# A change to a kernel

A Trainium2 kernel in raw Bass. Each change is traced through the code before it is run; then its result is given, and at the end why.

## The inputs

From the reference program:

~~~python
kernel_name = 'mk_perceiver_d2_seqx_r4_f1c90a'
~~~

The reference program's inputs, by name, type and shape:

~~~text
x: float32 [8, 64, 512]
ctx_1024: float32 [8, 1601, 256]
mask_BxS2_bf1: bool [8, 1601]
L0_xattn_Wq: float32 [512, 512]
L0_xattn_bq: float32 [512]
L0_xattn_Wk: float32 [256, 512]
L0_xattn_bk: float32 [512]
L0_xattn_Wv: float32 [256, 512]
L0_xattn_bv: float32 [512]
L0_xattn_Wkv_dca: float32 [256, 1024]
L0_xattn_bkv_dca: float32 [1024]
L0_xattn_qn_w: float32 [32]
L0_xattn_qn_b: float32 [32]
L0_xattn_kn_w: float32 [32]
L0_xattn_kn_b: float32 [32]
L0_xattn_kn_dca_w: float32 [32]
L0_xattn_kn_dca_b: float32 [32]
L0_xattn_Wo: float32 [512, 512]
L0_xattn_bo: float32 [512]
L0_attn_W_Q: float32 [16, 128, 512]
L0_attn_W_K: float32 [16, 128, 512]
L0_attn_W_V: float32 [16, 128, 512]
L0_attn_W_O: float32 [16, 512, 128]
L0_ffn_gate_w: float32 [8, 512]
L0_ffn_w_up: float32 [1408, 512]
L0_ffn_w_gate: float32 [1408, 512]
L0_ffn_w_down: float32 [512, 1408]
L0_ffn_up_A: float32 [8, 16, 512]
L0_ffn_up_B: float32 [8, 1408, 16]
L0_ffn_gate_A: float32 [8, 16, 512]
L0_ffn_gate_B: float32 [8, 1408, 16]
L0_ffn_down_A: float32 [8, 16, 1408]
L0_ffn_down_B: float32 [8, 512, 16]
L1_xattn_Wq: float32 [512, 2048]
L1_xattn_Wk: float32 [256, 1024]
L1_xattn_Wv: float32 [256, 1024]
L1_xattn_Wo: float32 [2048, 512]
L1_attn_w_qkv: float32 [2560, 512]
L1_attn_w_o: float32 [512, 2048]
L1_ffn_w_up: float32 [1024, 512]
L1_ffn_w_down: float32 [512, 1024]
~~~

## The kernel

This version passes the check below. Parts that the changes do not touch are left out, as marked.

~~~python
from contextlib import ExitStack
import numpy as np
import concourse.bass as bass
import concourse.mybir as mybir
F32 = mybir.dt.float32
F32R = mybir.dt.float32r
BF16 = mybir.dt.bfloat16
U8 = mybir.dt.uint8
U32 = mybir.dt.uint32
ALU = mybir.AluOpType
ACT = mybir.ActivationFunctionType
AX = mybir.AxisListType
P = 128
B, S, D = 8, 64, 512
T = B * S // P
DC = D // P
KEYS, DKV = 1601, 256
CC = DKV // P
# ... lines 19 to 24 left out
class Stage:
    held = []
    def __init__(self, nc, name):
        self.nc, self.name, self.stack = nc, name, ExitStack()
    def __enter__(self):
        return self
    def __exit__(self, *exc):
        return self.stack.__exit__(*exc)
    def sb(self, name, shape, dt=F32):
        return self.stack.enter_context(self.nc.sbuf_tensor(f"{self.name}_{name}", shape, dt))
    def psum(self):
        return self.stack.enter_context(self.nc.psum_tensor(f"{self.name}_ps", [P, 8, BANK], F32))
    def sem(self, name):
        Stage.held.append(self.nc.alloc_semaphore(f"{self.name}_{name}"))
        return Stage.held[-1]
# ... lines 40 to 53 left out
        self.steps, self.part, self.place, self.counts = steps, None, {}, {}
    def begin(self, part):
        self.part = part
# ... lines 57 to 65 left out
def split(v, hi, lo, exact):
    return v.tensor_tensor(lo, exact, hi.bitcast(F32), ALU.subtract)
def matmul3(pe, out, lhs, rhs, start, stop, **kw):
    pe.matmul(out, lhs[0], rhs[0], start=start, stop=False, **kw)
    pe.matmul(out, lhs[0], rhs[1], start=False, stop=False, **kw)
    return pe.matmul(out, lhs[1], rhs[0], start=False, stop=stop, **kw)
class Link:
    def __init__(self, st, name):
        self.sem, self.n = st.sem(name), 0
# ... lines 75 to 83 left out
    def __init__(self, st, c, ps, banks=(0, 1), transposed=True, apart=False):
        self.c, self.ps, self.banks, self.transposed, self.apart = c, ps, banks, transposed, apart
# ... lines 86 to 134 left out
    def __init__(self, st, c, ps, banks, xT, apart=False):
        super().__init__(st, c, ps, banks, apart=apart)
# ... lines 137 to 182 left out
        loaded = st.sem("loaded")
        with nc.Block() as block:
            @block.sync
            def _(sp):
                sp.dma_start(c.X[:, :, :], x.rearrange("b s d -> (b s) d").rearrange("(t p) d -> p t d", p=P)
                             ).then_inc(loaded, 16)
                sp.dma_start(c.ident[:, :], c.tables["identity"]).then_inc(loaded, 16)
                sp.wait_ge(loaded, 32)
            @block.vector
            def _(v):
                v.memset(c.minus_half[:, :], -0.5)
# ... lines 194 to 198 left out
            def _(sp):
                sp.dma_start(out.rearrange("b s d -> (b s) d").rearrange("(t p) d -> p t d", p=P), c.X[:, :, :]
                             ).then_inc(stored, 16)
                sp.wait_ge(stored, 16)
class SmallSoftmax:
    def __init__(self, st, scale, mask, groups=T, keys=P):
# ... lines 205 to 249 left out
KT = FULL + 1
QK_EPS = 1e-6
SCALE0 = HD0 ** -0.5
TILES = 2 * KT
# ... lines 254 to 269 left out
        ps = st.psum()
# ... lines 271 to 277 left out
        wo, bo = c.xn, st.sb("bo", [P, D])
        wo_loaded = st.sem("wo_loaded")
# ... lines 280 to 322 left out
        projected = st.sem("projected")
# ... lines 324 to 342 left out
            def _(sp):
                def load(sem, dst, src):
                    sp.dma_start(dst, src).then_inc(sem, 16)
                load(loaded_wq, wq[:, :, :], d["L0_xattn_Wq"].rearrange("(c p) n -> p c n", p=P))
                load(loaded_bq, bq[:, :], row(d["L0_xattn_bq"]).partition_broadcast(P))
                load(loaded_w, wraw[0][:, :, :], d["L0_xattn_Wk"].rearrange("(c p) n -> p c n", p=P))
                load(loaded_w, wraw[1][:, :, :], d["L0_xattn_Wv"].rearrange("(c p) n -> p c n", p=P))
                load(loaded_w, braw[:, 0:D], row(d["L0_xattn_bk"]).partition_broadcast(P))
                load(loaded_w, braw[:, D:2 * D], row(d["L0_xattn_bv"]).partition_broadcast(P))
                for b in range(B):
                    load(loaded_side, yside[b * DCA:(b + 1) * DCA, :], d["ctx_1024"][b, MAIN0:KEYS, :])
                load(loaded_side, wside[:, :, :], d["L0_xattn_Wkv_dca"].rearrange("(c p) n -> p c n", p=P))
                load(loaded_side, bside[:, :], row(d["L0_xattn_bkv_dca"][0:D]).partition_broadcast(P))
                for j in range(4):
                    rows = slice(32 * j, 32 * j + 32)
                    for tile, w, bias in ((qn, d["L0_xattn_qn_w"], d["L0_xattn_qn_b"]), (kn, d["L0_xattn_kn_w"], d["L0_xattn_kn_b"]),
                                          (sn, d["L0_xattn_kn_dca_w"], d["L0_xattn_kn_dca_b"])):
                        for i, a in enumerate((w, bias)):
                            sp.dma_start(tile[rows, i:i + 1], a.rearrange("(p a) -> p a", a=1)).then_inc(loaded_m, 16)
                sp.dma_start(mask[:, :], c.tables["side_mask"]).then_inc(loaded_mask, 16)
                load_context(sp, d["ctx_1024"][0])
# ... lines 364 to 576 left out
def x0_main_attention(nc, c, d, ps, qT, wkv, bk, kn, ctxT, y, load_context, y_loaded, load_output):
    with Stage(nc, "x0b") as st:
# ... lines 579 to 584 left out
        yT = [st.sb(f"yT{i}", [P, CC, MAIN0 + 1], F32R) for i in range(2)]
# ... lines 586 to 639 left out
        k_done, sq_done, w_made, w_done, rstd_done = (st.sem("k_done"), st.sem("sq_done"), st.sem("w_made"),
                                                      st.sem("w_done"), st.sem("rstd_done"))
        w_kept, w_turned = st.sem("w_kept"), st.sem("w_turned")
        v_done, q_placed = st.sem("v_done"), st.sem("q_placed")
        begun, scored, kept, max_done = st.sem("begun"), st.sem("scored"), st.sem("kept"), st.sem("max_done")
# ... lines 645 to 661 left out
        with nc.Block() as block:
            @block.sync
            def _(sp):
                for b in range(1, B):
                    sp.wait_ge(y_done, 8 * b)
                    load_context(sp, d["ctx_1024"][b])
                load_output(sp)
# ... lines 669 to 847 left out
                steps(lambda e: deviations(0, e[1], e[2]) if e[0] == "T" else None, step)
            @block.vector
            def _(v):
# ... lines 851 to 867 left out
                def take(seq, e):
                    bank, nth = place[seq, e]
                    if e[0] == "Y":
# ... lines 871 to 873 left out
                        hi, lo = (a[:, ch, t0 * P:t0 * P + n] for a in yT)
# ... lines 875 to 1048 left out
def x0_output(nc, c, d, ps, ctxT, wo, bo, wo_loaded):
    with Stage(nc, "x0c") as st:
        projected, biased = st.sem("projected"), st.sem("biased")
        with nc.Block() as block:
            @block.tensor
            def _(pe):
                pe.wait_ge(wo_loaded, 32)
                for t in range(T):
                    for g in range(HG0):
                        mm = pe.matmul(ps[:, t, :], ctxT[:, g, t * P:(t + 1) * P], wo[:, g, :],
                                       start=(g == 0), stop=(g == HG0 - 1))
                    mm.then_inc(projected, 1)
            @block.vector
            def _(v):
                v.wait_ge(wo_loaded, 32)
                for t in range(T):
                    v.tensor_tensor(c.X[:, t, :], c.X[:, t, :], bo[:, :], ALU.add).then_inc(biased, 1)
                for t in range(T):
                    v.wait_ge(biased, t + 1)
                    v.wait_ge(projected, t + 1)
                    v.tensor_tensor(c.X[:, t, :], c.X[:, t, :], ps[:, t, :], ALU.add)
HA, HDA = 16, 128
def self_attention_0(nc, c, d):
    with Stage(nc, "a0") as st:
        ps = st.psum()
        wn = [[st.sb(f"wn{u}{k}", [P, D]) for k in range(3)] for u in range(2)]
        won = [st.sb(f"won{u}", [P, DC, P]) for u in range(2)]
        split_pair = lambda name, shape: [st.sb(f"{name}{i}", shape, F32R) for i in ("hi", "lo")]
# ... lines 1077 to 1080 left out
        zT = [split_pair(f"zT{u}", [P, 2, T // 2, P]) for u in range(2)]
# ... lines 1082 to 1094 left out
        z_hi, z_done = st.sem("z_hi"), st.sem("z_done")
        projected, apart = st.sem("projected"), st.sem("apart")
# ... lines 1097 to 1113 left out
        for part in ("prologue", "body", "last"):
# ... lines 1115 to 1138 left out
        with nc.Block() as block:
            @block.sync
            def _(sp):
                def load_qkv(u, h):
                    for k, w in enumerate(sources):
                        sp.dma_start(wn[u][k][:, :], w[h].rearrange("a e d -> (a e) d")).then_inc(wn_loaded[u], 16)
                def load_out(u, h):
                    sp.dma_start(won[u][:, :, :], d["L0_attn_W_O"][h].rearrange("a (t p) e -> p (a t) e", p=P)
                                 ).then_inc(won_loaded[u], 16)
                for u in range(2):
                    load_qkv(u, slice(u, u + 1))
                    load_out(u, slice(u, u + 1))
                    sp.dma_start(causal[S * u:S * u + S, :], c.tables["causal"][S * u:S * u + S, S * u:S * u + S]
                                 ).then_inc(mask_loaded, 16)
                with sp.Fori(0, HA // 2 - 1) as i:
                    for u in range(2):
                        sp.wait_ge(wT_done, 3 * (2 * i + u) + 3)
                        load_qkv(u, bass.ds(2 * i + u + 2, 1))
                        sp.wait_ge(wo_done, 2 * i + u + 1)
                        load_out(u, bass.ds(2 * i + u + 2, 1))
            @block.gpsimd
            def _(g):
                ln.gpsimd(g)
            @block.tensor
            def _(pe):
                pe.sem_inc(sm.probs_flipped, 2)
                pe.sem_inc(sm.masked, 2)
                def body(part, i, first):
                    for off, op, k in plan(part):
# ... lines 1168 to 1209 left out
                        if op == "F":
                            pe.wait_ge(sm.probs_ready, h + 1)
                            tiles = sm.probs[u][:, :, :].rearrange("p t k -> p (t k)")
# ... lines 1213 to 1242 left out
            def _(act):
                def body(part, i, first):
                    for off, op, k in plan(part):
# ... lines 1246 to 1254 left out
                        if op == "W":
                            hi = wvT[0][:, :, u, :] if k == 2 else wT[u][k][0][:, :, :]
# ... lines 1257 to 1278 left out
            def _(v):
# ... lines 1280 to 1284 left out
                def body(part, i, first):
                    for off, op, k in plan(part):
# ... lines 1287 to 1298 left out
                        if op in "WG":
                            src, done = wait_full(v, part, i, (off, op, k))
                            src = src.rearrange("p (j e) -> p j e", j=DC)
                            if op == "W":
                                v.wait_ge(wT_hi, 3 * h + (k + 1))
                                hi, lo = [a[:, :, u, :] for a in wvT] if k == 2 else [a[:, :, :] for a in wT[u][k]]
                            else:
                                v.wait_ge(wo_hi, h + 1)
                                hi, lo = [a[:, :].rearrange("p (j e) -> p j e", j=DC) for a in woT[u]]
# ... lines 1308 to 1324 left out
        ps = st.psum()
# ... lines 1326 to 1332 left out
def ffn_routing(nc, c, d, ps, cb, mk, a0, ad, bdT):
    with Stage(nc, "fr") as st:
# ... lines 1335 to 1345 left out
        pair = st.sb("pair", [P, 2, T, 2])
# ... lines 1347 to 1350 left out
        loaded, loaded_b = st.sem("loaded"), st.sem("loaded_b")
# ... lines 1352 to 1361 left out
            def _(sp):
                for dst, src in ((gw[:, :], d["L0_ffn_gate_w"]), (pick[:, :, :], c.tables["pick"]), (expert[:, :], c.tables["expert"]),
                                 (an[0][:, :], d["L0_ffn_up_A"].rearrange("e r d -> (e r) d")),
                                 (an[1][:, :], d["L0_ffn_gate_A"].rearrange("e r d -> (e r) d"))):
                    sp.dma_start(dst, src).then_inc(loaded, 16)
                for t in range(DC):
                    sp.dma_start(bdn[:, t, :].rearrange("p (e r) -> p e r", e=E),
                                 d["L0_ffn_down_B"][:, t * P:(t + 1) * P, :].rearrange("e p r -> p e r")
                                 ).then_inc(loaded_b, 16)
            @block.gpsimd
            def _(g):
                ln.gpsimd(g)
# ... lines 1374 to 1416 left out
            def _(act):
                act.wait_ge(gw_flipped, 1)
                act.activation(gwT[:, :, :], ps[:, 2, 0:DC * E].rearrange("p (j e) -> p j e", j=DC), ACT.Copy
                               ).then_inc(gw_done, 1)
                for k in range(2):
                    act.wait_ge(an_flipped, k + 1)
                    act.activation(aT[k][:, :, :].rearrange("p j e -> p (j e)"), ps[:, 3 + k, :], ACT.Copy
                                   ).then_inc(aT_done, 1)
                act.wait_ge(bd_flipped, 1)
                act.activation(bdT[:, :], ps[:, 5, :], ACT.Copy).then_inc(bd_flipped, 1)
                ln.scalar(act)
                act.wait_ge(exp_in, 1)
                act.activation(pairT[:, 0, :], pairT[:, 0, :], ACT.Exp).then_inc(exp_out, 1)
# ... lines 1430 to 1467 left out
def ffn_hidden(nc, c, d, ps, cb, mk, a0, ad, bdT):
    with Stage(nc, "fh") as st:
        split_pair = lambda name, shape: [st.sb(f"{name}{i}", shape, F32R) for i in ("hi", "lo")]
# ... lines 1471 to 1482 left out
        both = [st.sb(f"both{u}", [P, B * S]) for u in range(2)]
# ... lines 1484 to 1486 left out
        loaded = [st.sem(f"loaded{u}") for u in range(2)]
        loaded_d = [st.sem(f"loaded_d{u}") for u in range(2)]
        x_hi, x_done = st.sem("x_hi"), st.sem("x_done")
        w_hi, w_done = st.sem("w_hi"), st.sem("w_done")
# ... lines 1491 to 1496 left out
        projected = st.sem("projected")
# ... lines 1498 to 1502 left out
        U, G, LOW = ps[:, 2, :], ps[:, 3, :], (ps[:, 4, :], ps[:, 5, :])
# ... lines 1504 to 1516 left out
        for part in ("prologue", "body", "last"):
# ... lines 1518 to 1541 left out
        with nc.Block() as block:
# ... lines 1543 to 1570 left out
            def _(pe):
# ... lines 1572 to 1575 left out
                def body(part, i, first):
                    for off, op, k in plan(part):
# ... lines 1578 to 1592 left out
                        if op in "UG":
# ... lines 1594 to 1601 left out
                            if k == 0 and m == 0:
                                pe.wait_ge(w_done, 3 * h + 3)
# ... lines 1604 to 1613 left out
                for t in range(T):
# ... lines 1615 to 1621 left out
                    pe.matmul(bank, low[0][:, cols], bdT[:, :], start=False, stop=True).then_inc(projected, 1)
            @block.scalar
            def _(act):
# ... lines 1625 to 1631 left out
                def body(part, i, first):
                    for off, op, k in plan(part):
# ... lines 1634 to 1636 left out
                        if op == "w":
                            act.activation(wT[u][k][0][:, :], src, ACT.Copy).then_inc(w_hi, 1)
                        if op == "l":
                            act.activation(adT[u][:, :], src[:, 2 * P:3 * P], ACT.Copy).then_inc(w_hi, 1)
                            act.activation(bT[u][0][:, :], src[:, 0:2 * P], ACT.Copy).then_inc(w_hi, 1)
# ... lines 1642 to 1650 left out
            def _(g_):
                def body(part, i, first):
                    for off, op, k in plan(part):
                        u, h = (off + 1) % 2, first + off
                        if op == "G" and k == 1:
                            hi, lo = (a[:, bass.ds(h, 1), :].rearrange("p a n -> p (a n)") for a in mixed)
                            g_.wait_ge(both_done, h + 1)
                            g_.sem_inc(apart, 1)
                            g_.tensor_copy(hi, both[u][:, :]).then_inc(mixed_hi, 1)
                            g_.wait_ge(mixed_hi, h + 1)
                            g_.sem_inc(apart, 1)
                            split(g_, hi, lo, both[u][:, :]).then_inc(mixed_done, 1)
                steps(g_, body)
            @block.vector
            def _(v):
# ... lines 1666 to 1670 left out
                for n, (exact, (hi, lo)) in enumerate(parts):
                    v.wait_ge(x_hi, n + 1)
                    split(v, hi, lo, exact).then_inc(x_done, 1)
                v.wait_ge(x_done, DC + 4)
                def body(part, i, first):
                    for off, op, k in plan(part):
                        u, h = (off + 1) % 2, first + off
                        if op in "wld":
                            src, done = wait_full(v, part, i, (off, op.upper(), k))
                            if op == "d":
                                v.wait_ge(wd_hi, h + 1)
                                hi, lo = (a[:, bass.ds(h, 1), :].rearrange("p a n -> p (a n)") for a in wdT)
                            elif op == "w":
                                v.wait_ge(w_hi, 4 * h + (k + 1))
                                hi, lo = (a[:, :] for a in wT[u][k])
                            else:
                                v.wait_ge(w_hi, 4 * h + 4)
                                hi, lo = (a[:, :] for a in bT[u])
                            split(v, hi, lo, src[:, 0:2 * P] if op == "l" else src).then_inc(done, 1)
                            wait_copied(v, part, i, (off, op.upper(), k))
                            v.sem_inc(wd_done if op == "d" else w_done, 1)
                        if op == "G":
                            v.wait_ge(silu_done, 2 * h + k + 3)
                            v.wait_ge(g_ready, 2 * h + k + 1)
                            v.tensor_tensor(prod[k], silu[k], G, ALU.mult).then_inc(prod_done, 1)
                            v.wait_ge(prod_done, 2 * h + k + 3)
                            v.tensor_tensor(ch[u][k], prod[k], cb[k][:, :], ALU.mult).then_inc(ch_done, 1)
                            if k == 1:
# ... lines 1699 to 1702 left out
                                v.tensor_tensor(both[u][:, :], ch[u][0], ch[u][1], ALU.add
# ... lines 1704 to 1710 left out
                v.tensor_tensor(low[0][:, :], low[0][:, :], low[1][:, :], ALU.add).then_inc(low_done, 1)
                for t in range(T):
                    v.wait_ge(projected, t + 1)
                    v.tensor_tensor(c.X[:, t, :], c.X[:, t, :], ps[:, (2, 3, 6, 7)[t], :], ALU.add)
H1, HD1, KV1 = 16, 128, 8
PAIRS1 = H1 // 2
# ... lines 1717 to 1722 stand in the diff
        qz = st.sb("qz", [P, H1, B * S])
        wkT = st.sb("wkT", [P, KV1, CC * P])
        y = st.sb("y", [P, KT, DKV])
# ... lines 1726 to 1728 left out
        def load_context(sp, row, j):
            t0, n = QUADS1[j]
            if n > 1:
                sp.dma_start(y[:, t0:t0 + n, :], row[t0 * P:(t0 + n) * P].rearrange("(t p) n -> p t n", p=P)
                             ).then_inc(y_loaded[j], 16)
            else:
# ... lines 1735 to 1741 stand in the diff
        wq = st.sb("wq", [P, DC, H1 * HD1])
        w2 = [st.sb(f"wq{i}", [P, DC, H1 * HD1], F32R) for i in ("hi", "lo")]
        xT = [st.sb(f"xT{i}", [P, DC, B * S], F32R) for i in ("hi", "lo")]
        ln = NormSplit(st, c, ps, (0, 1, 6, 7), xT)
        wk = st.sb("wk", [P, CC, KV1 * HD1])
        w_hi, w_done, first_done = st.sem("w_hi"), st.sem("w_done"), st.sem("first_done")
        wq_loaded, wk_loaded = [st.sem(f"wq_loaded{i}") for i in range(PARTS)], st.sem("wk_loaded")
        mask_cleared = st.sem("mask_cleared")
        part = lambda i: slice(i * H1 * HD1 // PARTS, (i + 1) * H1 * HD1 // PARTS)
        flips = [Bank(st, ps, 2 + i, 0) for i in range(2)]
        q_banks = [Bank(st, ps, 4 + i, 0) for i in range(2)]
        with nc.Block() as block:
            @block.sync
            def _(sp):
                for i in range(PARTS):
                    sp.dma_start(wq[:, :, part(i)], d["L1_xattn_Wq"][:, part(i)].rearrange("(c p) n -> p c n", p=P)
                                 ).then_inc(wq_loaded[i], 16)
                    if i == 0:
                        sp.dma_start(wk[:, :, :], d["L1_xattn_Wk"].rearrange("(c p) n -> p c n", p=P)).then_inc(wk_loaded, 16)
                for j in range(len(QUADS1)):
                    load_context(sp, d["ctx_1024"][0], j)
                sp.wait_ge(mask_cleared, 1)
                for b in range(B):
                    keys = d["mask_BxS2_bf1"][b:b + 1, :]
                    sp.dma_start(mask8[KT * b:KT * b + FULL, :], keys[:, 0:FULL * P].rearrange("a (t p) -> (a t) p", p=P)
                                 ).then_inc(mask_loaded, 16)
                    sp.dma_start(mask8[KT * b + FULL:KT * b + KT, 0:TAIL1], keys[:, FULL * P:KEYS]).then_inc(mask_loaded, 16)
            @block.gpsimd
            def _(g):
                ln.gpsimd(g)
                g.wait_ge(w_hi, 1)
                split(g, w2[0][:, :, part(0)], w2[1][:, :, part(0)], wq[:, :, part(0)]).then_inc(first_done, 1)
                g.memset(mask8[:, :], 0).then_inc(mask_cleared, 1)
            @block.tensor
            def _(pe):
# ... lines 1777 to 1786 left out
                for h in range(H1):
# ... lines 1788 to 1790 left out
                    else:
                        pe.wait_ge(w_done, h // 2)
                    for j in range(DC):
                        mm = matmul3(pe, out, [a[:, j, h * P:(h + 1) * P] for a in w2], [a[:, j, :] for a in xT],
# ... lines 1795 to 1797 left out
            def _(act):
                for bank in (*flips, *q_banks):
                    act.sem_inc(bank.free, 1)
                def high(i):
                    act.wait_ge(wq_loaded[i], 16)
                    act.activation(w2[0][:, :, part(i)], wq[:, :, part(i)], ACT.Copy).then_inc(w_hi, 1)
                high(0)
                ln.scalar(act)
                high(1)
                for f in range(KV1 // 2):
                    src = flips[f % 2].wait_full(act, 0, f // 2)
                    act.activation(wkT[:, 2 * f:2 * f + 2, :].rearrange("p m n -> p (m n)"), src, ACT.Copy
                                   ).then_inc(flips[f % 2].free, 1)
                for h in range(H1):
                    if h % 2 == 0 and h < H1 - 4:
                        high(h // 2 + 2)
                    src = q_banks[h % 2].wait_full(act, 0, h // 2)
                    act.activation(qz[:, h, :], src, ACT.Copy).then_inc(q_banks[h % 2].free, 1)
            @block.vector
            def _(v):
                ln.vector(v)
                ln.vector_low(v)
                for i in range(1, PARTS):
                    v.wait_ge(w_hi, i + 1)
                    split(v, w2[0][:, :, part(i)], w2[1][:, :, part(i)], wq[:, :, part(i)]).then_inc(w_done, 1)
def x1_attention(nc, c, d, ps, qz, wkT, y, mask8, load_context, y_loaded, mask_loaded):
    with Stage(nc, "x1b") as st:
        LIFE, LAG_SUB, LAG_HI, LAG_LO, LAG_PV = 17, 14, 15, 16, 17
        SLOTS = LIFE + 1
        COLS = H1 * S // 2
        yv = [st.sb(f"yv{i}", [P, KT, DKV], F32R) for i in range(2)]
        yT = [st.sb(f"yT{i}", [P, CC, KEYS], F32R) for i in range(2)]
        qy = [st.sb(f"qy{i}", [P, CC, H1 * S], F32R) for i in range(2)]
        ring = st.sb("ring", [P, SLOTS, COLS])
        p2 = [st.sb(f"p{i}", [P, 4, COLS], F32R) for i in ("hi", "lo")]
        out_sb = st.sb("out_sb", [P, CC, COLS])
        py = st.sb("py", [P, CC, COLS])
        maskT = st.sb("maskT", [P, KT * B])
        keymask = st.sb("keymask", [P, KT])
        rowmax = st.sb("rowmax", [P, 2, 4])
        inverse = st.sb("inverse", [P, 2, 4])
        wv = c.xn[:, :, :].rearrange("p t n -> p (t n)").rearrange("p (k n) -> p k n", k=CC)
# ... lines 1840 to 1845 stand in the diff
        HERE = {1: ("Y", 2, 0), 3: ("Y", 2, 1), 5: ("Y", 3, 0), 6: ("Y", 3, 1), 7: ("Q", 1, 0), 8: ("Q", 1, 1)}
# ... lines 1847 to 1852 stand in the diff
            if n in AHEAD and part != "last":
                return 1, AHEAD[n], PIECES + list(AHEAD).index(n)
            return None
        def piece_parts(kind, i, ch):
            if kind == "Q":
                return [a[:, ch, COLS * i:COLS * (i + 1)] for a in qy]
            t0, n = QUADS1[i]
            return [a[:, ch, t0 * P:t0 * P + (n * P if n > 1 else TAIL1)] for a in yT]
# ... lines 1861 to 1865 left out
        piece_full, piece_hi, piece_done = st.sem("piece_full"), st.sem("piece_hi"), st.sem("piece_done")
        yv_hi, yv_done = st.sem("yv_hi"), st.sem("yv_done")
        scored, max_done, kept = st.sem("scored"), st.sem("max_done"), st.sem("kept")
        shifted, exp_done, summed = st.sem("shifted"), st.sem("exp_done"), st.sem("summed")
        p_hi, p_done, pv_done = st.sem("p_hi"), st.sem("p_done"), st.sem("pv_done")
        max_flipped, rowmax_done = st.sem("max_flipped"), st.sem("rowmax_done")
# ... lines 1872 to 1877 stand in the diff
            for n in range(TILES):
                step("first", 0, 0, n)
# ... lines 1880 to 1883 left out
            for n in range(TILES + 22):
                step("last", B - 1, (B - 1) % 2, n)
        with nc.Block() as block:
            @block.sync
            def _(sp):
                sp.dma_start(wv, d["L1_xattn_Wv"].rearrange("(c p) n -> p c n", p=P)).then_inc(wv_loaded, 16)
                with sp.Fori(0, B - 1) as b:
                    sp.wait_ge(piece_done, PIECES * b + (PIECES - 2))
# ... lines 1892 to 1897 stand in the diff
                    out = ps[:, YQ_BANK + ch, :]
                    if not (isinstance(number, int) and number < 2):
                        pe.wait_ge(piece_done, number - 1)
# ... lines 1901 to 1907 left out
                    else:
                        for h in range(4 * i, 4 * i + 4):
                            mm = pe.matmul(out[:, (h % 4) * P:(h % 4 + 1) * P], wkT[:, h, ch * P:(ch + 1) * P],
                                           qz[:, 2 * h:2 * h + 2, bass.ds(seq * S, S)], start=True, stop=True)
# ... lines 1912 to 1915 left out
                pe.transpose(ps[:, X_BANK, 0:KT * B], mask_rows[0:KT * B, :], c.ident[0:KT * B, 0:KT * B]
                             ).then_inc(mask_flipped, 1)
# ... lines 1918 to 1923 stand in the diff
                        pe.wait_ge(rowmax_done, 2 * seq + f + 1)
                        if not (part == "first" and f == 0):
# ... lines 1926 to 1931 left out
                    if f is not None:
                        pe.wait_ge(summed, (KT - 1) * (2 * seq + f + 1))
                        pe.wait_ge(rowmax_done, 2 * B if part == "last" and f == 1 else 2 * seq + f + 2)
# ... lines 1935 to 1944 left out
                    if n < TILES:
# ... lines 1946 to 1948 left out
                        if needed:
                            pe.wait_ge(piece_done, PIECES * seq + needed)
                        if not (part == "first" and n < 2):
                            pe.wait_ge(kept, TILES * seq + (n - 1))
                        for ch in range(CC):
                            mm = matmul3(pe, ps[0:m, S_BANK + n % 2, :], [a[:, ch, kt * P:kt * P + m] for a in yT],
                                         [a[:, ch, COLS * half:COLS * (half + 1)] for a in qy],
# ... lines 1956 to 1958 left out
                    if f is not None:
                        pe.wait_ge(max_done, (KT - 1) * (2 * seq + f + 1))
                        pe.wait_ge(out_done, 2 * seq + f + 1)
# ... lines 1962 to 1965 left out
                    if t is not None:
# ... lines 1967 to 1969 left out
                        if half == 0:
                            pe.wait_ge(yv_done, KT * (seq if t >= 0 else seq - 1) + (kt + 1))
# ... lines 1972 to 1977 left out
                        mm.then_inc(pv_done, 1)
                    made = piece_at(part, n)
# ... lines 1980 to 1985 stand in the diff
                        if part == "first":
                            pe.wait_ge(wv_loaded, 16)
                        for i in range(4):
                            pair = 4 * (f % 2) + i
                            for ch in range(CC):
                                mm = pe.matmul(ps[:, X_BANK, i * P:(i + 1) * P], wv[:, ch, pair * P:(pair + 1) * P],
# ... lines 1992 to 1997 stand in the diff
                    t = lagged(part, n, LAG_SUB)
                    if t is not None and t % KT:
# ... lines 2000 to 2002 left out
                        if kt == 1:
                            g_.wait_ge(sum_flipped, 2 * seq + t // KT + 1)
                            old = ring[0:m, key_slot(par, t - 1, LIFE), :]
                        else:
                            g_.wait_ge(summed, (KT - 1) * (2 * seq + t // KT) + (kt - 1))
                        g_.wait_ge(exp_done, TILES * seq + (t + 1))
                        g_.sem_inc(apart, 1)
                        g_.tensor_tensor(total[half][0:m, :], old, src, ALU.add).then_inc(summed, 1)
                    kt = n - SPLIT_FROM
                    if 0 <= kt < KT:
                        m = size(kt)
# ... lines 2014 to 2019 stand in the diff
                v.wait_ge(mask_loaded, 2 * B * 16)
                v.tensor_scalar(mask_rows[0:KT * B, :], mask8[:, :], 1.0, BIG, ALU.subtract, ALU.mult).then_inc(mask_ready, 1)
                v.wait_ge(mask_flipped, 1)
                v.tensor_copy(maskT[:, :], ps[:, X_BANK, 0:KT * B]).then_inc(ready, 1)
                def low_piece(kind, i, ch, number):
                    hi, lo = piece_parts(kind, i, ch)
                    v.wait_ge(piece_hi, number + 1)
                    split(v, hi, lo, ps[:, YQ_BANK + ch, 0:piece_width(kind, i)]).then_inc(piece_done, 1)
                for number, (kind, i, ch) in enumerate(AHEAD.values()):
                    low_piece(kind, i, ch, number)
                def step(part, seq, par, n):
                    t = lagged(part, n, LAG_LO)
                    if t is not None:
# ... lines 2033 to 2035 left out
                        split(v, p2[0][0:m, slot, :], p2[1][0:m, slot, :], ring[0:m, key_slot(par, t, LIFE), :]
                              ).then_inc(p_done, 1)
                    t = lagged(part, n, LAG_SUB)
                    if t is not None:
# ... lines 2040 to 2043 left out
                        v.wait_ge(kept, TILES * seq + (t + 1))
                        v.tensor_tensor(slot, slot, ps[0:m, M_BANK, :], ALU.subtract).then_inc(shifted, 1)
                    f = half_at(part, n, 28)
                    if f is not None:
                        inv = inverse[:, f % 2, :]
                        v.wait_ge(sum_flipped, 2 * seq + f + 3)
                        v.tensor_reduce(inv, four(ps[:, X_BANK, :]), AX.X, ALU.add).then_inc(rowsum_done, 1)
# ... lines 2051 to 2056 left out
                    if made:
                        low_piece(*made[1], PIECES * seq + made[2])
                    if n < TILES and n % KT:
# ... lines 2060 to 2062 left out
                        if kt == 1:
                            v.wait_ge(kept, TILES * seq + n)
# ... lines 2065 to 2070 left out
                        v.scalar_tensor_tensor(run[half][0:m, :], ps[0:m, S_BANK + n % 2, :], keymask[0:m, kt:kt + 1],
                                               old, ALU.add, ALU.max).then_inc(max_done, 1)
                    f = half_at(part, n, 13)
                    if f is not None:
                        v.wait_ge(max_flipped, 2 * seq + f + 1)
                        v.tensor_reduce(rowmax[:, f % 2, :], four(ps[:, X_BANK, :]), AX.X, ALU.max).then_inc(rowmax_done, 1)
                    f = half_at(part, n, 30)
                    if f is not None:
                        v.wait_ge(sum_spread, 2 * seq + f + 1)
                        v.wait_ge(out_full, 2 * seq + f + 1)
# ... lines 2081 to 2093 stand in the diff
                act.wait_ge(ready, 1)
                set_keymask(slice(0, KT))
                for number, (kind, i, ch) in enumerate(AHEAD.values()):
                    high_piece(kind, i, ch, number)
                def step(part, seq, par, n):
# ... lines 2099 to 2106 left out
                    if made:
                        high_piece(*made[1], PIECES * seq + made[2])
# ... lines 2109 to 2123 left out
                    if n < TILES:
# ... lines 2125 to 2136 left out
                        act.activation(ring[0:m, key_slot(par, n, LIFE), :], ps[0:m, S_BANK + n % 2, :], ACT.Identity,
                                       bias=keymask[0:m, kt:kt + 1]).then_inc(kept, 1)
                    if n == TILES - 1 and part != "last":
                        act.wait_ge(max_done, (KT - 1) * (2 * seq + 2))
                        act.wait_ge(kept, TILES * seq + TILES)
# ... lines 2142 to 2151 left out
                    f = half_at(part, n, 34)
                    if f is not None:
                        act.wait_ge(out_full, 2 * seq + f + 2)
# ... lines 2155 to 2209 stand in the diff
    with Stage(nc, "a1") as st:
        ps = st.psum()
        split_pair = lambda name, shape: [st.sb(f"{name}{i}", shape, F32R) for i in ("hi", "lo")]
# ... lines 2213 to 2215 left out
        wT = [split_pair(f"wT{u}", [P, DC * P]) for u in range(2)]
        woT = [split_pair(f"woT{u}", [P, D]) for u in range(2)]
        wkT = split_pair("wkT", [P, DC, 2, HDR])
        wvT = st.sb("wvT", [P, DC, HDR])
        xT = split_pair("xT", [P, DC, B * S])
        zT = [split_pair(f"zT{u}", [P, 2, T // 2, P]) for u in range(2)]
# ... lines 2222 to 2240 left out
        z_hi, z_done = st.sem("z_hi"), st.sem("z_done")
# ... lines 2242 to 2246 left out
        projected = st.sem("projected")
        full = [st.sem(f"full{i}") for i in range(4)]
        free = [st.sem(f"free{i}") for i in range(4)]
        def window(off, text):
            return [(off + {"W": 1, "Q": 1, "A": 1, "F": -1, "V": -1, "O": -2}.get(w[0], 0), w[0], int(w[1:] or 0))
                    for w in text.split()]
        HEAD = "W R0 F0 F1 O G S Q N V C"
        INNER = "W R0 F0 F1 O G S Q N V"
        TAIL = "W R0 A0 F0 F1 O G A1 S"
        PAIRS = KVR * PAIRSR
        STEPS = KVR - 1
        def plan(part):
            if part == "prologue":
                return (window(1, "A0 L A1 W X") + window(2, "B") + window(1, "Q") + window(2, "R1 W R0 G S C Q N")
                        + window(3, "W R0 F0 F1 G S Q N V"))
# ... lines 2262 to 2267 left out
        for part in ("prologue", "body", "last"):
# ... lines 2269 to 2296 left out
        with nc.Block() as block:
# ... lines 2298 to 2336 left out
            def _(g_):
                ln.gpsimd(g_)
                g_.wait_ge(tables_loaded, 80)
                def body(part, i, first):
                    for off, op, k in plan(part):
                        if op != "R":
                            continue
                        n = rotation_no(part, i, off, k)
                        src = plain[2 if k else off % 2]
                        g_.wait_ge(plain_done, n + 1)
                        first_query = k == 0 and (off + 2) % PAIRSR == 0
                        g_.wait_ge(rotated, n if first_query else n + 1)
                        g_.sem_inc(apart, 1)
                        g_.tensor_tensor(straight[k][:, :], src[:, :], cosine[:, :], ALU.mult).then_inc(straight_done, 1)
                steps(g_, body)
                gpsimd_after(g_)
            @block.tensor
            def _(pe):
                pe.sem_inc(sm.probs_flipped, 2)
                pe.sem_inc(sm.masked, 2)
                def body(part, i, first):
                    for off, op, k in plan(part):
# ... lines 2359 to 2432 left out
                        if op == "V":
                            used = [sched.find(part, i, name)[0] for name in fills(off, op, k)]
# ... lines 2435 to 2464 left out
            def _(act):
                def body(part, i, first):
                    for off, op, k in plan(part):
# ... lines 2468 to 2489 left out
                        if op == "A":
                            both = src[:, 0:DC * HDR].rearrange("p (j n) -> p j n", n=HDR)
# ... lines 2492 to 2510 left out
            def _(v):
# ... lines 2512 to 2515 left out
                def body(part, i, first):
                    for off, op, k in plan(part):
# ... lines 2518 to 2537 left out
                        if op == "A":
                            if k == 0:
                                src, done = wait_full(v, part, i, (off, op, k))
                                v.wait_ge(kv_hi, 2 * g + 2)
                                both = src[:, 0:DC * HDR].rearrange("p (j n) -> p j n", n=HDR)
# ... lines 2543 to 2570 left out
def self_attention_1_and_ffn(nc, c, d):
    with Stage(nc, "fw") as st:
# ... lines 2573 to 2577 left out
        loaded, hada_loaded = [st.sem(f"loaded{k}") for k in range(2)], st.sem("hada_loaded")
# ... lines 2579 to 2601 left out
def ternary_ffn(nc, c, d, wn, signed, wsum, loaded, signs_done, sums_done, low):
    with Stage(nc, "tf") as st:
        ps = st.psum()
# ... lines 2605 to 2610 left out
        xT = [st.sb(f"xT{i}", [P, DC, B * S], F32R) for i in ("hi", "lo")]
# ... lines 2612 to 2615 left out
        hT = [st.sb(f"hT{i}", [P, 8, P], F32R) for i in ("hi", "lo")]
# ... lines 2617 to 2628 left out
        both = lambda ap: ap.rearrange("p a n -> p (a n)")
# ... lines 2630 to 2635 left out
            def _(g):
                ln.gpsimd(g)
                for t in range(T):
                    rows = slice(t * P, (t + 1) * P)
                    g.wait_ge(x_hi, t + 1)
                    split(g, xT[0][:, :, rows], xT[1][:, :, rows], c.xT[:, :, rows]).then_inc(x_done, 1)
# ... lines 2642 to 2852 left out
        self.X = sb("X", [P, T, D])
# ... lines 2854 to 2888 left out
~~~

## The check

Each version is built for the chip and then run in the instruction-level simulator with its race detector on. The run must end, and the outputs must be finite and agree with the reference within bounds. A version can fail by a data race, a semaphore race, a deadlock, NaN or inf, wrong values, a read of memory that it has not written, or a refusal by the build. The simulator fills memory that was never written with NaN and refuses most reads of bytes that still belong to an earlier tile.

## Change 1, to the kernel above

~~~diff
--- before.py
+++ after.py
@@ -1717,6 +1717,8 @@
 SCALE1 = HD1 ** -0.5
 TAIL1 = KEYS - FULL * P
 QUADS1 = [(0, 4), (4, 4), (8, 4), (FULL, 1)]
+OUT_PAIR = 2
+OUT_BANKS = (0, 1, 5, 6)
 def cross_attention_1(nc, c, d):
     with Stage(nc, "x1") as st:
         ps = st.psum()
@@ -1735,7 +1737,6 @@
                 sp.dma_start(y[0:TAIL1, FULL, :], row[FULL * P:KEYS]).then_inc(y_loaded[j], 16)
         x1_queries(nc, c, d, ps, qz, wkT, mask8, load_context, mask_loaded)
         x1_attention(nc, c, d, ps, qz, wkT, y, mask8, load_context, y_loaded, mask_loaded)
-        x1_output(nc, c, d, ps, qz)
 def x1_queries(nc, c, d, ps, qz, wkT, mask8, load_context, mask_loaded):
     PARTS = H1 // 2
     with Stage(nc, "x1a") as st:
@@ -1840,6 +1841,11 @@
         run = [c.xT[:, f, :] for f in range(2)]
         total = [c.xT[:, 2 + f, :] for f in range(2)]
         mask_rows = ring[:, 0, 0:P]
+        pair = lambda ap: ap.rearrange("p (h n) -> p h n", h=OUT_PAIR)
+        tiles = OUT_PAIR * D // DKV
+        wo = [pair(y[:, tiles * i:tiles * (i + 1), :].rearrange("p t n -> p (t n)")) for i in range(3)]
+        w2 = [[pair(a[:, 0, 0:OUT_PAIR * D]) for a in both] for both in (qy, yT)]
+        z2 = [[pair(a[:, 1, 0:OUT_PAIR * B * S]) for a in both] for both in (qy, yT)]
         S_BANK, O_BANK, M_BANK, YQ_BANK, X_BANK = 0, 2, 4, 5, 7
         size = lambda kt: P if kt < FULL else TAIL1
         four = lambda ap: ap.rearrange("p (t n) -> p t n", t=4)
@@ -1847,6 +1853,7 @@
         AHEAD = {14: ("Q", 0, 0), 16: ("Q", 0, 1), 19: ("Y", 0, 0), 20: ("Y", 0, 1), 21: ("Y", 1, 0), 22: ("Y", 1, 1)}
         PIECES = len(HERE) + len(AHEAD)
         SPLIT_FROM = 5
+        W_AT, Z_AT, NEXT_AT = TILES + 1, TILES + 10, TILES + 17
         def piece_at(part, n):
             if n in HERE:
                 return 0, HERE[n], len(AHEAD) + list(HERE).index(n)
@@ -1872,6 +1879,10 @@
         max_spread = st.sem("max_spread")
         sum_flipped, rowsum_done = st.sem("sum_flipped"), st.sem("rowsum_done")
         sum_spread, out_kept = st.sem("sum_spread"), st.sem("out_kept")
+        wo_loaded = [st.sem(f"wo_loaded{i}") for i in range(H1 // OUT_PAIR)]
+        w_hi, w_done, z_hi, z_done = st.sem("w_hi"), st.sem("w_done"), st.sem("z_hi"), st.sem("z_done")
+        w_first, z_first = st.sem("w_first"), st.sem("z_first")
+        used, projected = st.sem("used"), st.sem("projected")
         normed, out_full, out_done = st.sem("normed"), st.sem("out_full"), st.sem("out_done")
         apart = st.sem("apart")
         def steps(eng, step):
@@ -1892,6 +1903,15 @@
                     for j in range(len(QUADS1)):
                         sp.wait_ge(yv_done, KT * b + (min(4 * j + 4, KT)))
                         load_context(sp, d["ctx_1024"][bass.ds(b + 1, 1)].rearrange("a k n -> (a k) n"), j)
+                sp.wait_ge(piece_done, PIECES * B)
+                sp.wait_ge(yv_done, KT * B)
+                for i in range(H1 // OUT_PAIR):
+                    if i == len(wo):
+                        sp.wait_ge(w_first, 1)
+                    elif i > len(wo):
+                        sp.wait_ge(w_done, i - len(wo))
+                    sp.dma_start(wo[i % len(wo)], d["L1_xattn_Wo"][i * OUT_PAIR * P:(i + 1) * OUT_PAIR * P, :]
+                                 .rearrange("(h p) n -> p h n", p=P)).then_inc(wo_loaded[i], 16)
             @block.tensor
             def _(pe):
                 def make_piece(seq, kind, i, ch, number):
@@ -1918,6 +1938,24 @@
                 pe.wait_ge(ready, 1)
                 for number, (kind, i, ch) in enumerate(AHEAD.values()):
                     make_piece(0, kind, i, ch, number)
+                def make_output(i):
+                    if i:
+                        pe.wait_ge(w_done, i)
+                        pe.wait_ge(z_done, i)
+                    else:
+                        pe.wait_ge(w_first, 1)
+                        pe.wait_ge(z_first, 1)
+                        pe.wait_ge(kept, TILES * B)
+                    last = i == H1 // OUT_PAIR - 1
+                    for t in range(T):
+                        for j in range(OUT_PAIR):
+                            mm = matmul3(pe, ps[:, OUT_BANKS[t], :], [a[:, j, t * P:(t + 1) * P] for a in z2[i % 2]],
+                                         [a[:, j, :] for a in w2[i % 2]], start=(i == 0 and j == 0),
+                                         stop=(last and j == OUT_PAIR - 1))
+                        if last:
+                            mm.then_inc(projected, 1)
+                    if not last:
+                        mm.then_inc(used, 1)
                 def step(part, seq, par, n):
                     f = half_at(part, n, 14)
                     if f is not None:
@@ -1980,6 +2018,8 @@
                     if made:
                         ahead, (kind, i, ch), number = made
                         make_piece(seq + ahead, kind, i, ch, PIECES * seq + number)
+                    if part == "last" and n == TILES + 19:
+                        make_output(0)
                     f = half_at(part, n, 33)
                     if f is not None:
                         pe.wait_ge(normed, 2 * (2 * seq + f) + 2)
@@ -1992,6 +2032,8 @@
                                                py[:, ch, i * P:(i + 1) * P], start=(ch == 0), stop=(ch == CC - 1))
                         mm.then_inc(out_full, 1)
                 steps(pe, step)
+                for i in range(1, H1 // OUT_PAIR):
+                    make_output(i)
             @block.gpsimd
             def _(g_):
                 def step(part, seq, par, n):
@@ -2014,6 +2056,12 @@
                         hi, lo = (a[0:m, kt, :] for a in yv)
                         g_.wait_ge(yv_hi, KT * seq + (kt + 1))
                         split(g_, hi, lo, y[0:m, kt, :]).then_inc(yv_done, 1)
+                    if part == "last" and n == W_AT:
+                        g_.wait_ge(w_hi, 1)
+                        split(g_, *w2[0], wo[0]).then_inc(w_first, 1)
+                    if part == "last" and n == TILES + 16:
+                        g_.wait_ge(z_hi, 1)
+                        split(g_, *z2[0], qz[:, 0:OUT_PAIR, :]).then_inc(z_first, 1)
                 steps(g_, step)
             @block.vector
             def _(v):
@@ -2081,13 +2129,30 @@
                         for ch in range(CC):
                             v.wait_ge(out_kept, 2 * (2 * seq + f) + (ch + 1))
                             v.tensor_tensor(py[:, ch, :], out_sb[:, ch, :], ps[:, X_BANK, :], ALU.mult).then_inc(normed, 1)
+                    if part == "last" and n == NEXT_AT:
+                        low_parts(1)
+                def low_parts(i):
+                    v.wait_ge(z_hi, i + 1)
+                    split(v, *z2[i % 2], qz[:, OUT_PAIR * i:OUT_PAIR * (i + 1), :]).then_inc(z_done, 1)
+                    v.wait_ge(w_hi, i + 1)
+                    split(v, *w2[i % 2], wo[i % len(wo)]).then_inc(w_done, 1)
                 steps(v, step)
+                for i in range(2, H1 // OUT_PAIR):
+                    low_parts(i)
+                for t in range(T):
+                    v.wait_ge(projected, t + 1)
+                    v.tensor_tensor(c.X[:, t, :], c.X[:, t, :], ps[:, OUT_BANKS[t], :], ALU.add)
             @block.scalar
             def _(act):
                 def high_piece(kind, i, ch, number):
                     act.wait_ge(piece_full, number + 1)
                     act.activation(piece_parts(kind, i, ch)[0], ps[:, YQ_BANK + ch, 0:piece_width(kind, i)], ACT.Copy
                                    ).then_inc(piece_hi, 1)
+                def high_weights(i):
+                    act.wait_ge(wo_loaded[i], 16)
+                    act.activation(w2[i % 2][0], wo[i % len(wo)], ACT.Copy).then_inc(w_hi, 1)
+                def high_rows(i):
+                    act.activation(z2[i % 2][0], qz[:, OUT_PAIR * i:OUT_PAIR * (i + 1), :], ACT.Copy).then_inc(z_hi, 1)
                 def set_keymask(b):
                     act.activation(keymask[:, :], maskT[:, b], ACT.Copy).then_inc(keymask_set, 1)
                 act.sem_inc(out_done, 2)
@@ -2155,55 +2220,20 @@
                         heads = slice(8 * (f % 2), 8 * (f % 2) + 8)
                         act.activation(qz[:, heads, bass.ds((seq if f >= 0 else seq - 1) * S, S)],
                                        ps[:, X_BANK, :].rearrange("p (h s) -> p h s", s=S), ACT.Copy).then_inc(out_done, 1)
+                    if part == "last" and n == W_AT:
+                        high_weights(0)
+                    if part == "last" and n == Z_AT:
+                        act.wait_ge(out_done, 2 * B + 1)
+                        high_rows(0)
+                    if part == "last" and n == NEXT_AT:
+                        high_rows(1)
+                        high_weights(1)
                 steps(act, step)
-def x1_output(nc, c, d, ps, zT):
-    with Stage(nc, "x1c") as st:
-        G = 2
-        split_pair = lambda name, shape: [st.sb(f"{name}{i}", shape, F32R) for i in ("hi", "lo")]
-        wo = [st.sb(f"wo{i}", [P, G, D]) for i in range(H1 // G)]
-        w2 = [split_pair(f"w{u}", [P, G, D]) for u in range(2)]
-        z2 = [split_pair(f"z{u}", [P, G, B * S]) for u in range(2)]
-        loaded, projected = [st.sem(f"loaded{i}") for i in range(H1 // G)], st.sem("projected")
-        w_hi, z_hi, w_done, z_done = st.sem("w_hi"), st.sem("z_hi"), st.sem("w_done"), st.sem("z_done")
-        used = st.sem("used")
-        with nc.Block() as block:
-            @block.sync
-            def _(sp):
-                for i in range(H1 // G):
-                    sp.dma_start(wo[i][:, :, :], d["L1_xattn_Wo"][i * G * P:(i + 1) * G * P, :]
-                                 .rearrange("(h p) n -> p h n", p=P)).then_inc(loaded[i], 16)
-            @block.tensor
-            def _(pe):
-                for i in range(H1 // G):
-                    pe.wait_ge(w_done, i + 1)
-                    pe.wait_ge(z_done, i + 1)
-                    for t in range(T):
-                        for j in range(G):
-                            h = G * i + j
-                            mm = matmul3(pe, ps[:, t, :], [a[:, j, t * P:(t + 1) * P] for a in z2[i % 2]],
-                                         [a[:, j, :] for a in w2[i % 2]], start=(h == 0), stop=(h == H1 - 1))
-                        if i == H1 // G - 1:
-                            mm.then_inc(projected, 1)
-                    if i < H1 // G - 1:
-                        mm.then_inc(used, 1)
-            @block.scalar
-            def _(act):
-                for i in range(H1 // G):
-                    if i >= 2:
-                        act.wait_ge(used, i - 1)
-                    act.activation(z2[i % 2][0][:, :, :], zT[:, G * i:G * i + G, :], ACT.Copy).then_inc(z_hi, 1)
-                    act.wait_ge(loaded[i], 16)
-                    act.activation(w2[i % 2][0][:, :, :], wo[i][:, :, :], ACT.Copy).then_inc(w_hi, 1)
-            @block.vector
-            def _(v):
-                for i in range(H1 // G):
-                    v.wait_ge(z_hi, i + 1)
-                    split(v, z2[i % 2][0][:, :, :], z2[i % 2][1][:, :, :], zT[:, G * i:G * i + G, :]).then_inc(z_done, 1)
-                    v.wait_ge(w_hi, i + 1)
-                    split(v, w2[i % 2][0][:, :, :], w2[i % 2][1][:, :, :], wo[i][:, :, :]).then_inc(w_done, 1)
-                for t in range(T):
-                    v.wait_ge(projected, t + 1)
-                    v.tensor_tensor(c.X[:, t, :], c.X[:, t, :], ps[:, t, :], ALU.add)
+                act.wait_ge(out_done, 2 * B + 2)
+                for i in range(2, H1 // OUT_PAIR):
+                    act.wait_ge(used, i - 1)
+                    high_rows(i)
+                    high_weights(i)
 HR, KVR, HDR = 32, 4, 64
 PAIRSR = HR // KVR // 2
 def self_attention_1(nc, c, d, load_after, gpsimd_after, scalar_after):
~~~

### Trace

1. Hunks in order.
   - Constants: `OUT_PAIR = 2`, `OUT_BANKS = (0, 1, 5, 6)`.
   - The call of `x1_output` goes.
   - Views: `wo` (three, over `y`), and `w2` and `z2` (channels 0 and 1 of `qy` and `yT`).
   - `W_AT, Z_AT, NEXT_AT` = 27, 36, 43, with TILES = 26.
   - 16 semaphores: eight `wo_loaded`, then `w_hi, w_done, z_hi, z_done, w_first, z_first, used, projected`.
   - sync: eight weight loads after the loop.
   - tensor: `make_output`, pair 0 at n = 45, pairs 1 to 7 after the steps.
   - gpsimd: low parts of pair 0 at n = 27 and 42.
   - vector: `low_parts(1)` at n = 43, 2 to 7 afterwards, then the four adds into `c.X`.
   - scalar: high parts at n = 27, 36 and 43, the rest afterwards. The body of `x1_output` goes.

2. Shapes. KEYS = 1601 and P = 128 give FULL = 12, KT = 13, TAIL1 = 65. `tiles` = 2·512/256 = 4, so `wo[0..2]` take y tiles 0-3, 4-7 and 8-11 of 13; each view is [128, 2, 512]. `qy` rows have 1024 elements and `yT` rows 1601, so `a[:, 0, 0:1024]` and `a[:, 1, 0:1024]` fit. `B * S` = 512, so `z2` is [128, 2, 512], matching `qz[:, 2i:2i+2, :]`. The DMA source `(h p) n -> p h n` is [128, 2, 512]. `pair` is rebound in the tensor `step` (`pair = 4 * (f % 2) + i`), but only as a local there; the lambda is used only when the views are made.

3. Are the contents of `y` dead when sync overwrites them? y is read for pieces on the tensor engine, and for yv by the scalar and gpsimd engines. Pieces per batch are 12; the total is 6 + 8·6 + 7·6 = 96, since `part != "last"` bars AHEAD in the last part. `sp.wait_ge(piece_done, PIECES * B)` asks for exactly 96. `yv_done` reaches 13·8 = 104 at gpsimd n = 17, and 104 is asked. Each gpsimd split waits `yv_hi`, so the scalar reads precede it. Both counts are reachable before any new wait on those engines, which start at n = 27. Closed.

4. Weight ring.
   - Loads 0, 1, 2 go to `wo[0..2]` freely.
   - Load 3 goes to `wo[0]` after `w_first` 1; gpsimd read `wo[0]` for that, having waited `w_hi` 1, so the scalar read is done too.
   - Load 4 waits `w_done` 1, which `low_parts(1)` on `wo[1]` gives.
   - Load 5 waits 2 (`low_parts(2)`, `wo[2]`), load 6 waits 3 (`wo[0]`), load 7 waits 4 (`wo[1]`).
   Each wait names the previous tenant. Every load has its own semaphore, so the Trainium skill's warning about two DMAs in flight on one semaphore does not apply.

5. Can the scalar write into `qy` at n = 27 meet a score matmul? Scores end at n = 25. The scalar engine's `kept` at n = 25 reads that score's bank, so its wait for that score must precede it; the wait line itself is left out. The write comes two steps later on the same engine. For `yT` the write comes at n = 43. The lo writes by gpsimd and vector wait `w_hi` or `z_hi`, so they inherit that order. Nothing else reads `qy` or `yT` late: the PV matmuls use `yv` and `p2`.

6. Are the rows of `qz` finished when they are copied? `act.sem_inc(out_done, 2)` starts the count. After seven batches it is 16, and half 0 of batch 7 at n = 34 makes it 17 = 2·8 + 1, which is what `act.wait_ge(out_done, 2 * B + 1)` at n = 36 asks. That half writes heads 0 to 7; pairs 0 and 1 read heads 0 to 3. Half 1 at n = 47 writes heads 8 to 15, disjoint from the reads at 36 to 43. Its count is 18, awaited before pairs 2 to 7. Vector and gpsimd read `qz` after `z_hi`, hence after the same waits.

7. PSUM. `make_output(0)` at n = 45 starts groups in banks 0, 1, 5, 6.
   - Banks 0 and 1: scalar reads close with `pe.wait_ge(kept, TILES * B)` = 208. Vector max reads close with the tensor engine's `max_done` wait of 12·(2·7 + 1 + 1) = 192, met in the last part before n = 45.
   - Banks 5 and 6: the readers finish at `piece_done` 96, which sync awaited before load 0, which leads to `w_hi`, then `w_first`, on which the tensor engine waits.
   - Work at n = 46 and 47 uses bank 7 (`X_BANK`), so the groups left open elsewhere are not touched. The skill's PSUM page says a first matmul's clear covers its own 2 KiB bank only.
   `start` is true only for i = 0, j = 0, once per bank; the last stop is at i = 7, j = 1.

8. Double buffer.
   - Pair 2 overwrites `w2[0], z2[0]` after `used` 1, from `make_output(0)`. That matmul waited `w_first` and `z_first`, so gpsimd's reads are over.
   - Pair 3 waits `used` 2, from `make_output(1)`, which waited `w_done` 1 and `z_done` 1.
   - Pair 7 waits `used` 6; seven increments exist (i = 0 to 6).
   `low_parts(i)` waits `z_hi` i + 1 and `w_hi` i + 1: pair 1 asks 2, pair 7 asks 8, and eight increments of each exist. `make_output(7)` asks `w_done` 7, which is the seventh of `low_parts(1..7)`. Counts agree.

9. Is there a cycle?
   - Scalar n = 27 waits load 0, which needs gpsimd n = 17 and pieces from n ≤ 8.
   - Gpsimd n = 27 waits scalar n = 27; gpsimd n = 42 waits scalar n = 36; tensor n = 45 waits gpsimd n = 42.
   - Vector n = 43 finishes its `normed` work first, then `low_parts(1)` waits scalar n = 43, which waits only load 1 beyond its ordinary work.
   - Tensor n = 46 needs `normed` from vector n = 43, issued ahead of that wait. Scalar n = 47 needs tensor n = 46.
   - Load 3 waits `w_first` (gpsimd n = 27), load 4 waits vector n = 43.
   All arrows go to earlier work. The last part runs n = 0 to 47 (`TILES + 22`), so every chosen n occurs. `low_parts` is defined before `steps(v, step)`, so the name resolves.

10. Operands. Gpsimd touches only SBUF in both new splits. The matmul moving operand is 512 columns, one bank. The stationary slices of `yT` channel 1 are the kind of operand that the scores already take from `yT` (`a[:, ch, ...]`, ch = 1). Hi parts are F32R, written by ACTIVATE, lo parts by a subtract into F32R, as for pieces. Space does not grow, since `wo`, `w2` and `z2` are views and the buffers of `x1c` go. Semaphores: 14 removed, 16 added; a stage does not free its own on exit, where `Stage.held` is freed is left out, and two more is a small risk.

11. Final adds. `projected` rises once per t at i = 7, and vector waits t + 1 before reading `OUT_BANKS[t]`, while the tensor engine is on other banks. `c.X[:, t, :]` gets the same sum over 16 heads as the removed stage.

12. No fault found. The riskiest new access is the start of the output groups in the score and piece banks at n = 45, closed by `pe.wait_ge(kept, TILES * B)` together with `w_first` and the earlier `max_done` wait. What remains open is in left-out lines (the half schedule, the semaphore total). The forecast is a pass.

Verdict before the run: it passes the check (chance of passing: 87 in 100).

### Result

The version passed the check. It also gave the right result on a Trainium2 chip.

## Why change 1 passed

A near version failed with a semaphore race:

~~~text
SemaphoreRace: DVE (I-21485) increments semaphore 171:x1b_z_done from 1 to 2 and is not ordered after PE (I-19164)'s wait for it >= 1, which can be met by Pool (I-20154) (incremented it to 1) and also by this update: on hardware the wait may pass after either.
~~~

From that version to this one:

~~~diff
--- before.py
+++ after.py
@@ -1882,4 +1882,5 @@
         wo_loaded = [st.sem(f"wo_loaded{i}") for i in range(H1 // OUT_PAIR)]
         w_hi, w_done, z_hi, z_done = st.sem("w_hi"), st.sem("w_done"), st.sem("z_hi"), st.sem("z_done")
+        w_first, z_first = st.sem("w_first"), st.sem("z_first")
         used, projected = st.sem("used"), st.sem("projected")
         normed, out_full, out_done = st.sem("normed"), st.sem("out_full"), st.sem("out_done")
@@ -1906,6 +1907,8 @@
                 sp.wait_ge(yv_done, KT * B)
                 for i in range(H1 // OUT_PAIR):
-                    if i >= len(wo):
-                        sp.wait_ge(w_done, i - len(wo) + 1)
+                    if i == len(wo):
+                        sp.wait_ge(w_first, 1)
+                    elif i > len(wo):
+                        sp.wait_ge(w_done, i - len(wo))
                     sp.dma_start(wo[i % len(wo)], d["L1_xattn_Wo"][i * OUT_PAIR * P:(i + 1) * OUT_PAIR * P, :]
                                  .rearrange("(h p) n -> p h n", p=P)).then_inc(wo_loaded[i], 16)
@@ -1937,7 +1940,10 @@
                     make_piece(0, kind, i, ch, number)
                 def make_output(i):
-                    pe.wait_ge(w_done, i + 1)
-                    pe.wait_ge(z_done, i + 1)
-                    if i == 0:
+                    if i:
+                        pe.wait_ge(w_done, i)
+                        pe.wait_ge(z_done, i)
+                    else:
+                        pe.wait_ge(w_first, 1)
+                        pe.wait_ge(z_first, 1)
                         pe.wait_ge(kept, TILES * B)
                     last = i == H1 // OUT_PAIR - 1
@@ -2053,8 +2059,8 @@
                     if part == "last" and n == W_AT:
                         g_.wait_ge(w_hi, 1)
-                        split(g_, *w2[0], wo[0]).then_inc(w_done, 1)
+                        split(g_, *w2[0], wo[0]).then_inc(w_first, 1)
                     if part == "last" and n == TILES + 16:
                         g_.wait_ge(z_hi, 1)
-                        split(g_, *z2[0], qz[:, 0:OUT_PAIR, :]).then_inc(z_done, 1)
+                        split(g_, *z2[0], qz[:, 0:OUT_PAIR, :]).then_inc(z_first, 1)
                 steps(g_, step)
             @block.vector
~~~

It holds because each completion counter now has one incrementing engine. Pair 0's low parts come from Pool (`split(g_, *z2[0], qz[:, 0:OUT_PAIR, :]).then_inc(z_first, 1)`), all later pairs' from DVE in `low_parts`. PE's first output waits `w_first` 1 and `z_first` 1, which only Pool raises; later outputs wait `w_done` i and `z_done` i, which only DVE raises, pair 1 first.

In the near version both engines raised `z_done`. Pool's pair 0 split followed `z_hi` 1, DVE's pair 1 split followed `z_hi` 2, and nothing ordered the two. PE's `pe.wait_ge(z_done, i + 1)` at i = 0 asked for 1. The message says so: DVE I-21485 raises `x1b_z_done` from 1 to 2, unordered after PE I-19164's wait, which Pool I-20154 can also meet. Had DVE come first, PE could have read `z2[0]` low before Pool wrote it (not run).

`w_done` had the same two writers, on which PE's first output and the load that refills `wo[0]` waited; the message does not name it, and a second race there is not shown: Pool's increment at `W_AT` comes ahead of its last `summed`, which appears to gate DVE's `sum_flipped` wait before `low_parts(1)` (the schedule of the halves is left out). The rule: an increment that a wait did not count, and that could meet it, must be ordered after the wait or after the increments that the wait counted.

The trace in hindsight. The forecast was right. Step 8, with step 4, decided it: the counts of `used`, `w_done`, `z_hi` and `w_hi` recount correctly. Step 8 closed with "Counts agree" without asking which engines raise each counter, the very question the near version failed on; steps 4 and 9 name the right producers, so the closure is there only in part. Step 5 rested on the left-out scalar wait before `kept`, step 7 on left-out lines around the `max_done` wait, and step 10 on the unseen semaphore total; the pass settles these for this build.

To carry over. When the first item of a software pipeline is done on a different engine from the rest, check that no wait can be met by either engine's unordered increment on a shared semaphore; matching totals do not show this.
